# A change to a kernel

A Trainium2 kernel in raw Bass. Each change is traced through the code before it is run; then its result is given, and at the end why.

## The inputs

From the reference program:

~~~python
kernel_name = 'mk_audio_tower_d2_tok_audfeat2048_r4_163c24'
~~~

The reference program's inputs, by name, type and shape:

~~~text
x: float32 [64, 375, 64]
L0_tok_W: float32 [1024, 512]
L0_tok_b: float32 [512]
L0_tok_g1: float32 [1024]
L0_tok_b1: float32 [1024]
L0_tok_g2: float32 [512]
L0_tok_b2: float32 [512]
L0_attn_Wq: float32 [512, 2048]
L0_attn_Wk: float32 [512, 1024]
L0_attn_Wv: float32 [512, 1024]
L0_attn_Wg: float32 [512, 8]
L0_attn_Wc: float32 [2048, 512]
L0_attn_bc: float32 [512]
L0_ffn_gate_w: float32 [16, 512]
L0_ffn_expert_bias: float32 [16]
L0_ffn_w_gate: float32 [16, 256, 512]
L0_ffn_w_up: float32 [16, 256, 512]
L0_ffn_w_down: float32 [16, 512, 256]
L0_ffn_sw_gate: float32 [256, 512]
L0_ffn_sw_up: float32 [256, 512]
L0_ffn_sw_down: float32 [512, 256]
L1_attn_Wq: float32 [512, 512]
L1_attn_Wk: float32 [512, 128]
L1_attn_Wv: float32 [512, 128]
L1_attn_Wo: float32 [512, 512]
L1_ffn_w_gate: float32 [2048, 512]
L1_ffn_w_up: float32 [2048, 512]
L1_ffn_w_down: float32 [512, 2048]
~~~

## The kernel

This version passes the check below. Parts that the changes do not touch are left out, as marked.

~~~python
from contextlib import ExitStack
import numpy as np
import concourse.bass as bass
from concourse import mybir
P = 128
SEQS, SL = 64, 23
T = SEQS * SL
NT = (T + P - 1) // P
TP = NT * P
AT = 4 * SL
CW = 4 * AT
CH = T // CW
DIN, D = 1024, 512
KI, KD = DIN // P, D // P
HEADS, REP, DH = 8, 2, 128
# ... lines 16 to 33 left out
WS = 256.0
GATE_OFFSET = 6.906768
AS = 16.0
MAGIC = 12582912.0
NEG = -1.0e30
F32 = mybir.dt.float32
F16 = mybir.dt.float16
# ... lines 41 to 46 left out
ds = bass.ds
def free(n):
    return n + 1
def ready(n):
    return n + 3
class Order:
# ... lines 53 to 64 left out
    def enter(self, i, per):
        self.base, self.per = self.at + self.n, per
        self.at, self.n = self.base + i * per, 0
# ... lines 68 to 70 left out
def pipeline(eng, n, steps, order=None, ordered=0, turns=2, after=None):
# ... lines 72 to 79 left out
        if after and t in after:
# ... lines 81 to 92 left out
        if after and t in after:
            after[t]()
def build(nc, t, out):
    ctx = ExitStack()
    with ctx:
        def sb(name, shape, dt=F32):
            return ctx.enter_context(nc.sbuf_tensor(name, shape, dt))
# ... lines 100 to 113 left out
        tok = sb("tok", [P, NT])
# ... lines 115 to 117 left out
        tab_e = sb("tab_e", [P, RT], I32)
        tab_end = sb("tab_end", [P, EXP], I32)
        slot = sb("slot", [P, NT, TOPK], U32)
# ... lines 121 to 128 stand in the diff
        sinT = sb("sinT", [P, CW])
        bcol = sb("bcol", [P, KD])
        ebias = sb("ebias", [P, EXP])
        gst = sb("gst", [P, KD, HEADS + EXP])
        gw = [sb(f"gw_{x}", [P, KD, HEADS + EXP], F16) for x in ("hi", "lo")]
# ... lines 134 to 163 left out
        fT = nT[0][:].rearrange("p a b -> p (a b)")[:, 0:2 * FF].bitcast(BF16).rearrange("p (x a b) -> p x a b", x=2, b=P)
        qi = nT[1][:].rearrange("p a b -> p (a b)").bitcast(BF16).rearrange("p (k d) -> p k d", d=D)
        og, sgl = [st_a[:, x * 1024:(x + 1) * 1024].rearrange("p (a b) -> p a b", a=2) for x in range(2)]
# ... lines 167 to 173 stand in the diff
                return {n: c.enter_context(nc.sbuf_tensor(n, s, d)) for n, s, d in specs}
        A = phase([("xt", [P, 2, DIN], F32), ("xh", [P, 2, DIN], F32), ("g1", [P, KI], F32), ("g1s", [P, KI], F32),
                   ("b1", [P, KI], F32), ("b1b", [P, KI, P], F32), ("bst", [P, 6, 2, 6], F32), ("mv", [P, 6, 2], F32),
                   ("nb", [P, 6], F32), ("tb", [P, D], F32), ("g2", [P, D], F32), ("b2", [P, D], F32),
# ... lines 178 to 188 stand in the diff
            DG = {n: c.enter_context(nc.sbuf_tensor(n, s, d)) for n, s, d in [
                ("qw", [P, 3, 8192], BF16)]}
            Q = phase([("rt", [P, 8, NT, EXP], F32), ("m8", [P, NT, 8], F32), ("need", [P, NT], F32),
                       ("xg", [P, 4, XW], F16), ("xT", [P, 2, 8, P], F16), ("hh", [P, 2, 2, FI], F16),
                       ("hT", [P, 2, 4, P], F16), ("yt", [P, 4, D], F32), ("Mh", [P, NT + 1, EXP], F16),
                       ("s0", [P, EXP], F32), ("s1", [P, EXP], F32), ("s2", [P, EXP], F32), ("s3", [P, EXP, EXP], F32),
                       ("tj", [P, NT, TOPK], F32), ("rj", [P, NT, TOPK], F32), ("te", [P, RT], F32), ("ix", [P, RT], F32)])
            wo = [c.enter_context(nc.sbuf_tensor(f"wo_{x}", [P, KD, D], F16)) for x in ("hi", "lo")]
            Fm = phase([("qraw", [P, 5, CW], F32), ("qs", [P, 5, CW], F32), ("qp", [P, 16, J4, 32], F32), ("kr", [P, CW], F32),
# ... lines 198 to 212 left out
        def sems(prefix, names):
            return [sem(f"{prefix}_{x}") for x in names.split()]
        consts_in = sem("consts_in")
        rows_in, first_in = sem("rows_in"), sem("first_in")
        ones_set = sem("ones_set")
        x_in = sems("x_in", "0 1")
        wt_in = sems("wt_in", "0 1")
# ... lines 220 to 224 left out
        passed = sem("passed")
# ... lines 226 to 228 left out
        a_norm, a_tr, a_hi, a_lo = sems("a", "norm tr hi lo")
        a_sx, a_gb, a_tb, a_tw = sems("a", "sx gb tb tw")
        a_mm, a_h = sems("a", "mm h")
        ln_bs, ln_st, ln_nr, ln_tr, ln_hi, ln_lo = sems("ln", "bs st nr tr hi lo")
        ln_sh = sem("ln_sh")
        g_mm, g_ln, g_lg, g_cum = sems("gate", "mm ln log cum")
        b_pj, b_ev = sems("b", "pj ev")
# ... lines 236 to 242 stand in the diff
        q_in, q_abs, q_sum, q_tot = sems("q", "in abs sum tot")
        t_in, t_done = sems("t_in", "0 1"), sem("t_done")
        r_mm, r_exp, r_done = sems("r", "mm exp done")
        es_in, es_hi, es_lo, es_out = sems("es", "in hi lo out")
        xs = sem("xs")
        ring = sems("ring", "0 1 2 3")
        RING_H = 16 * (NT // 4) + 16
        xg_in = sems("xg_in", "0 1 2 3")
        SLOTS_IN = [16 * len(range(x, RT, 4)) for x in range(4)]
        m_xt, m_xe, m_gu, m_sg, m_t, m_hi, m_lo, m_ht, m_he, m_dn, m_y = sems("m", "xt xe gu sg t hi lo ht he dn y")
        w_up, t_rd = sem("w_up"), sem("t_rd")
        y_out = sems("y_out", "0 1")
        sh_in = xg_in + y_out
        SHARES = SLOTS_IN + [16 * len(range(x, RT, 2)) for x in range(2)]
        wr_in = sems("wr_in", "0 1 2")
        init_out, cw_out = sem("init_out"), sem("cw_out")
        f_pj, f_ev, f_sh, f_cos, f_rope = sems("f", "pj ev sh cos rope")
        f_mk, f_sc, f_sb, f_ex, f_s, f_pad = sems("f", "mk sc sb ex s pad")
        f_pt, f_pe, f_av, f_hi, f_lo = sems("f", "pt pe av hi lo")
        w_mm, w_h, w_n, w_sq, w_am, w_r, w_q, w_tr, w_ev = sems("w", "mm h n sq am r q tr ev")
        x_gu, x_dq, x_sg, x_t, x_sq, x_am, x_q, x_tr, x_ev, x_dn, x_og = sems("x", "gu dq sg t sq am q tr ev dn og")
        out_st = sems("out_st", "0 1")
        block = ctx.enter_context(nc.Block())
        @block.sync
        def _(sp):
# ... lines 268 to 277 left out
            sp.dma_start(ident[:], t["ident"]).then_inc(first_in, 16)
            for j in range(2):
                sp.dma_start(A["xt"][:, j, :], t["x"][j]).then_inc(x_in[j], 16)
                sp.dma_start(wt_st[j], t["wt"][j]).then_inc(wt_in[j], 16)
            for x in ("tb", "g2", "b2"):
# ... lines 283 to 290 stand in the diff
                sp.dma_start(dst[:], t[src]).then_inc(consts_in, 16)
            sp.dma_start(ltri[:].rearrange("p a b -> p (a b)"), t["ltri"]).then_inc(consts_in, 16)
# ... lines 293 to 299 left out
            unit_a(0)
            sp.wait_ge(ones_set, 4)
# ... lines 302 to 311 stand in the diff
                    sp.dma_start(wq_st[:, m, :], t["ffq"][m, i]).then_inc(q_in, 16)
                sp.wait_ge(wa_lo, i + 1)
                unit_a(i + 1)
# ... lines 315 to 321 stand in the diff
            sp.wait_ge(wa_lo, HEADS)
            unit_a(HEADS)
            sp.wait_ge(wb_lo, HEADS)
            unit_b(HEADS)
            for k in range(NT):
                sp.wait_ge(xs, ready(k))
                sp.dma_start(xrow[1 + k * P:1 + (k + 1) * P, 0:D], xr[:, k % 4, :].bitcast(U32)).then_inc(ring[k % 4], 16)
            sp.wait_ge(es_out, 16 * EXP)
            sp.wait_ge(c_tr, ready(NT - 1))
# ... lines 331 to 351 left out
            with sp.Fori(0, NT // 2 - 1) as i:
                for p in range(2):
                    k = 2 * i + p
                    sp.wait_ge(x_og, k + 2)
                    sp.dma_start(out[ds(k * P, P), :], og[:, p, :]).then_inc(out_st[p], 16)
# ... lines 357 to 450 left out
        def _(act):
            act.sem_inc(ln_nr, 2)
            act.sem_inc(b_ev, 2)
# ... lines 454 to 461 left out
            def unit_a_hi(n, used=None, count=0):
                act.wait_ge(wa_in, 16 * (n + 1))
                if used is not None:
                    act.wait_ge(used, count)
                nc.scalar.activation(wa[0][:].rearrange("p a b -> p (a b)"), st_a[:], ACT.Copy, scale=WS).then_inc(wa_hi, 1)
            def unit_b_hi(n, used=None, count=0):
# ... lines 468 to 470 left out
                nc.scalar.activation(wb[0][:].rearrange("p a b -> p (a b)"), st_b[:], ACT.Copy, scale=WS).then_inc(wb_hi, 1)
            def ln_norm(use, k, p):
                act.wait_ge(ln_tr, free(use * NT + k))
                nc.scalar.activation(nrm[:, p, :], h[:, ds(k, 1), :].rearrange("p a b -> p (a b)"), ACT.Identity,
                                     bias=nb12[:, ds(k, 1)], scale=rt_out[:, ds(k, 1)]).then_inc(ln_nr, 1)
            def ln_high(n, k, bank):
                act.wait_ge(ln_tr, ready(n))
                nc.scalar.activation(nT[0][:, :, ds(k * P, P)],
                                     ps[:, bank, :].rearrange("p (a b) -> p a b", a=KD), ACT.Copy).then_inc(ln_hi, 1)
            def tok_weights():
                for j in range(2):
                    act.wait_ge(wt_in[j], 16)
                    act.wait_ge(a_gb, 1)
                    for b in range(4):
# ... lines 485 to 491 stand in the diff
                for j in range(2):
                    act.wait_ge(a_tr, 2 * k + j + 1)
                    nc.scalar.activation(A["xT_hi"][:, p, 4 * j:4 * j + 4, :],
                                         ps[:, j, :].rearrange("p (a b) -> p a b", a=4), ACT.Copy).then_inc(a_hi, 1)
            def x_norm(k, p, half):
                act.wait_ge(a_sx, k + 1)
                nc.scalar.activation(A["xh"][:, p, :], A["xt"][:, p, :], ACT.Identity, bias=A["nb"][:, p:p + 1],
                                     scale=rt_out[:, p:p + 1]).then_inc(a_norm, 1)
            def h_norm(k, p, half):
                act.wait_ge(ln_st, k + 1)
                act.wait_ge(ln_tr, free(k))
                nc.scalar.activation(nrm[:, p, :], h[:, ds(k, 1), :].rearrange("p a b -> p (a b)"), ACT.Identity,
                                     bias=A["nb"][:, 4 + p:5 + p], scale=rt_out[:, 4 + p:5 + p]).then_inc(ln_nr, 1)
            def biased(b0, b1):
                act.wait_ge(ones_set, 3)
                for blk in range(b0, b1):
                    nc.scalar.activation(big[:, blk, :], big[:, blk, :], ACT.Identity,
                                         bias=bcol[:, blk:blk + 1]).then_inc(acc_set, 1)
            pipeline(act, NT, [(1, tok_high), (4, lambda k, p, half: ln_high(k, k, 4 + p)), (0, x_norm), (3, h_norm)],
                     after={0: tok_weights, NT: lambda: biased(0, 2), NT + 1: lambda: biased(2, KD), NT + 2: lambda: unit_a_hi(0)})
            act.wait_ge(g_mm, 2)
            nc.scalar.activation(B["lt"][0:AT, 1, :], B["lt"][0:AT, 1, :], ACT.Exp, scale=-1.0).then_inc(g_ln, 1)
            act.wait_ge(g_ln, 1)
            nc.scalar.activation(B["lt"][0:AT, 1, :], B["lt"][0:AT, 1, :], ACT.Ln, bias=1.0).then_inc(g_ln, 1)
# ... lines 516 to 540 stand in the diff
                            act.wait_ge(q_sum, i + 1)
                        nc.scalar.activation(wq_st[:, c - 1, :], wq_st[:, c - 1, :], ACT.Abs,
# ... lines 543 to 558 stand in the diff
                act.wait_ge(xs, free(k))
                nc.scalar.activation(nrm[:, p % 2, :], h[:, ds(k, 1), :].rearrange("p a b -> p (a b)"), ACT.Identity,
                                     bias=nb12[:, ds(k, 1)], scale=rt_out[:, ds(k, 1)]).then_inc(ln_nr, 1)
            def row_high(k, p, half):
                act.wait_ge(ln_tr, ready(NT + k))
                nc.scalar.activation(nT[0][:, :, ds(k * P, P)],
                                     ps[:, 2 + p, 0:256].bitcast(F16).rearrange("p (a b) -> p a b", a=KD), ACT.Copy).then_inc(ln_hi, 1)
            pipeline(act, NT, [(0, row_norm), (2, row_high)], turns=4, after={3: lambda: act.wait_ge(ln_sh, 2)})
            act.wait_ge(r_mm, NT)
            nc.scalar.activation(Q["rt"][:, 0], ps[:, 0, 0:NT * EXP].rearrange("p (a b) -> p a b", a=NT), ACT.Exp,
                                 scale=-1.0 / WS).then_inc(r_exp, 1)
            def slots_turned(v, p):
                act.wait_ge(m_xt, v - SF + 1)
                nc.scalar.activation(Q["xT"][:, p].rearrange("p a b -> p (a b)"), ps[:, p, :].bitcast(F16), ACT.Copy).then_inc(m_xe, 1)
            def hidden_turned(v, p):
                act.wait_ge(m_ht, v + 1)
                nc.scalar.activation(Q["hT"][:, p].rearrange("p a b -> p (a b)"), ps[:, 4 + p, 0:256].bitcast(F16), ACT.Copy).then_inc(m_he, 1)
            def gate(v, p):
                act.wait_ge(m_gu, v + 1)
                act.wait_ge(m_t, free(v))
                nc.scalar.activation(sgt[:, p, :], ps[:, 2 + p, 0:FI], ACT.Silu, scale=1.0 / WS).then_inc(m_sg, 1)
                act.wait_ge(m_t, ready(v))
                nc.scalar.activation(Q["hh"][:, p, 0, :], ht, ACT.Copy).then_inc(m_hi, 1)
# ... lines 582 to 610 left out
            def moved(c, j):
                act.wait_ge(f_pj, 6 * c + j + 1)
                if j == 5:
                    if c > 1:
                        act.wait_ge(f_av, c - 1)
                    nc.scalar.activation(Fm["V1"][:, c % 2].rearrange("p a d -> p (a d)"), ps[:, 7, :], ACT.Copy,
                                         scale=AS / WS).then_inc(f_ev, 1)
# ... lines 618 to 696 left out
            def gated(k, p, half):
                def silu(f):
# ... lines 699 to 702 left out
                    nc.scalar.activation(sgl[:, f % 2, :], ps[:, 2 * (f % 2), :], ACT.Silu,
                                         scale=Gm["dqe"][:, p, 0:1]).then_inc(x_sg, 1)
# ... lines 705 to 722 left out
        def _(pe):
# ... lines 724 to 748 left out
            def tok_mm(k, p, half):
                pe.wait_ge(wt_lo, 2)
                pe.wait_ge(a_lo, 2 * k + 4)
                pe.wait_ge(a_h, free(k))
# ... lines 753 to 768 left out
            def gate_logits(a0, a1):
                pe.wait_ge(ln_lo, ready((a1 * AT - 1) // P))
                pe.wait_ge(gw_lo, 1)
                for a in range(a0, a1):
                    for b in range(KD):
                        x = [nT[0][:, b, a * AT:(a + 1) * AT], nT[1][:, b, a * AT:(a + 1) * AT]]
                        ins = split3(ps[0:AT, 6, a * HEADS:(a + 1) * HEADS], x,
                                     [gw[0][:, b, 0:HEADS], gw[1][:, b, 0:HEADS]], b == 0, b == KD - 1)
                return ins
            pipeline(pe, NT, [(1, tok_turn), (4, lambda k, p, half: ln_turn(k, p, 4 + p)), (2, tok_mm)],
# ... lines 779 to 787 stand in the diff
                                     [wb[x][:, r, blk * P:(blk + 1) * P] for x in range(2)],
                                     [B["yT_hi"][:, r, :], B["yT_lo"][:, r, :]], r == 0, r == REP - 1)
                    ins.then_inc(b_wc, 1)
            def head_project(g, c, j):
                pe.wait_ge(b_ev, free(5 * g + j))
                cols = slice(c * CW, (c + 1) * CW)
                for b in range(KD):
                    ins = split3(ps[:, j % 2, 0:CW], [wa[x][:, b, j * P:(j + 1) * P] for x in range(2)],
                                 [nT[x][:, b, cols] for x in range(2)], b == 0, b == KD - 1)
                ins.then_inc(b_pj, 1)
            def head(i, last):
                for c in range(CH):
                    g = CH * i + c
# ... lines 801 to 858 stand in the diff
            head(HEADS - 1, True)
            pe.wait_ge(q_sum, HEADS + 1)
            nc.tensor.matmul(ps[:, 0, 0:3], ones[:], asum[:], start=True, stop=True).then_inc(q_tot, 1)
            def route(k, p, half):
                pe.wait_ge(ln_lo, ready(NT + k))
                for b in range(KD):
                    ins = split3(ps[:, 0, ds(k * EXP, EXP)], [nT[x][:, b, ds(k * P, P)] for x in range(2)],
                                 [gw[x][:, b, HEADS:] for x in range(2)], b == 0, b == KD - 1)
                ins.then_inc(r_mm, 1)
            def c_turn(k, p, half):
                pe.wait_ge(c_h, free(k))
# ... lines 870 to 872 left out
            pe.wait_ge(b_acc, 4 * CH * HEADS + 2)
            for k in range(NT):
                c_turn(k, k % 2, k // 2)
            def row_turn(k, p, half):
                pe.wait_ge(xs, ready(k))
# ... lines 878 to 1037 left out
            def weighted(c):
                pe.wait_ge(f_ev, 6 * c + 7)
                if c + 1 < CH:
                    pe.wait_ge(f_sb, c + 2)
                else:
                    pe.wait_ge(f_lo, 4 * c)
                for w in range(4):
                    pe.wait_ge(f_pe, ready(4 * c + w))
                    for j in range(4):
                        r = slice(32 * j, 32 * j + 32)
                        for g in range(G4):
                            d = slice(HD * g, HD * (g + 1))
                            ins = nc.tensor.matmul(ps[d, 2 + j, w * AT:(w + 1) * AT].rearrange("p (a t) -> p a t", a=J4),
                                                   Fm["V1"][r, c % 2, w, d],
                                                   PT[r, w, g].rearrange("p (a t) -> p a t", a=J4)[:, :, 0:SL], start=True, stop=True)
                ins.then_inc(f_av, 1)
# ... lines 1054 to 1132 left out
        def _(dve):
# ... lines 1134 to 1159 left out
            def row(k):
# ... lines 1161 to 1211 left out
            def shift(kind, done, sem_out):
# ... lines 1213 to 1228 left out
            def x_low(j):
                def step(k, p, half):
                    dve.wait_ge(a_hi, 2 * k + j + 1)
                    V.tensor_tensor(A["xT_lo"][:, p, 4 * j:4 * j + 4, :], ps[:, j, :].rearrange("p (a b) -> p a b", a=4),
                                    A["xT_hi"][:, p, 4 * j:4 * j + 4, :], ALU.subtract).then_inc(a_lo, 1)
                return step
            def z_stats(k, p, half):
                dve.wait_ge(a_mm, ready(k))
# ... lines 1237 to 1248 left out
            def h_stats(k, p, half):
                order.until(at["h"])
                at[2] = order.mark(stats(row(k), 2, p, 0))
            def h_moments(k, p, half):
                moments(2, p, 1, rh_ask, 1e-5)
            pipeline(dve, NT, [(3, z_stats), (0, x_stats(0)), (3, z_moments), (0, x_stats(1)), (0, x_moments), (3, z_scaled),
# ... lines 1255 to 1261 stand in the diff
            dve.wait_ge(g_mm, 1)
# ... lines 1263 to 1280 stand in the diff
                                           ALU.add).then_inc(b_acc, 1)
            def expert_lo(e, x):
                if x == 0:
                    dve.wait_ge(es_hi, e + 1)
# ... lines 1285 to 1331 stand in the diff
                order(V.tensor_tensor(asum[:], asum[:], apart[:], ALU.add))
                dve.sem_inc(q_sum, 1)
                accumulate(g, c)
                order.leave(HEADS)
            unit_b_lo(HEADS)
# ... lines 1337 to 1340 left out
            def c_add(k, p, half):
                dve.wait_ge(c_tr, ready(k))
                V.tensor_tensor(row(k), ps[:, 2 + p, :], row(k), ALU.add).then_inc(c_h, 1)
            def c_stats(k, p, half):
                dve.wait_ge(c_h, k + 3)
                dve.sem_inc(passed, 1)
# ... lines 1347 to 1358 left out
            def row_split(k, p, half):
                dve.wait_ge(ln_nr, ready(NT + k))
# ... lines 1361 to 1363 left out
                V.tensor_tensor(xr[:, p, D:2 * D], nrm[:, p % 2, :], xr[:, p, 0:D], ALU.subtract).then_inc(xs, 1)
            def row_low(k, p, half):
                dve.wait_ge(ln_hi, NT + k + 1)
                V.tensor_copy(nT[1][:, :, ds(k * P, P)],
                              ps[:, 2 + p, 256:512].bitcast(F16).rearrange("p (a b) -> p a b", a=KD)).then_inc(ln_lo, 1)
# ... lines 1369 to 1387 left out
            def choose_last():
                src, dst = eq, ca
                for x in (1, 2, 4, 8):
                    V.tensor_copy(dst[:, :, 0:x], src[:, :, 0:x])
                    order(V.tensor_tensor(dst[:, :, x:], src[:, :, x:], src[:, :, 0:EXP - x], ALU.add))
                    src, dst = dst, (cb if dst is ca else ca)
# ... lines 1394 to 1463 left out
                V.tensor_scalar(Q["yt"][:, x, :], ps[:, 6 + p, :], 1.0 / (WS * AS), None, ALU.mult).then_inc(m_y, 1)
# ... lines 1465 to 1487 left out
            def ternary(i, u):
# ... lines 1489 to 1491 left out
                scale = wsc8[:].rearrange("p m b -> p (m b)")[:, ds(q, 1)]
# ... lines 1493 to 1571 left out
            def centred(c, lows=()):
                S = Sc[c % 2]
                dve.wait_ge(f_sc, c + 1)
                src = ps[:, 2:6, 0:CW].rearrange("p g (h s) -> p g h s", s=SL)
# ... lines 1576 to 1662 left out
            def row_scales(n, k0, k1):
                dve.wait_ge(w_am, k1)
                dve.wait_ge(rq_done, n + 1)
                sm = [Gm["sm"][:, x, k0:k1] for x in range(3)]
# ... lines 1667 to 1671 left out
            def quantize(k, p, half):
                src = xn[:, ds(k, 1), :].rearrange("p a b -> p (a b)")
                V.tensor_scalar(src, src, Gm["sm"][:, 2, ds(k, 1)], MAGIC, ALU.mult, ALU.add).then_inc(w_r, 1)
            def integers(k, p, half):
                dve.wait_ge(w_r, k + 1)
                V.tensor_scalar(qi[:, ds(k, 1), :].rearrange("p a b -> p (a b)"), xn[:, ds(k, 1), :].rearrange("p a b -> p (a b)"), MAGIC, 127.0,
                                ALU.subtract, ALU.min).then_inc(w_q, 1)
# ... lines 1679 to 1688 left out
            def chunk_max(f):
                def step(k, p, half):
                    dve.wait_ge(x_t, ready(4 * k + f))
# ... lines 1692 to 1706 left out
            def f_integers(k, p, half):
                dve.wait_ge(x_tr, 2 * k + 2)
                V.tensor_scalar(fi[:], ff[:, p, :], MAGIC, 127.0, ALU.subtract, ALU.min).then_inc(x_q, 1)
            def finish(k, p, half):
                dve.wait_ge(x_dn, ready(k))
# ... lines 1712 to 1718 left out
def constants():
    pos = np.arange(AT) % SL
# ... lines 1721 to 1728 stand in the diff
    sin = np.tile(np.sin(ang), (1, 2)).astype(np.float32)
    sin[:, :HD // 2] *= -1.0
    lane = np.arange(P) % HD
    p = np.arange(CW) % SL
    one = np.ones((P, 1), np.float32)
    lower = np.tril(np.ones((EXP, EXP), np.float32))
# ... lines 1735 to 1741 stand in the diff
    from concourse.bass_utils import run_bass_kernel_spmd
    f = {k: np.asarray(v) for k, v in inp.items()}
    def kmaj(w):
        return w.reshape(w.shape[0] // P, P, w.shape[1]).transpose(1, 0, 2)
    x = np.zeros((TP, DIN), np.float32)
    x[:T] = f["x"][:, :SL * 16].reshape(T, DIN)
# ... lines 1748 to 1788 left out
~~~

## The check

Each version is built for the chip and then run in the instruction-level simulator with its race detector on. The run must end, and the outputs must be finite and agree with the reference within bounds. A version can fail by a data race, a semaphore race, a deadlock, NaN or inf, wrong values, a read of memory that it has not written, or a refusal by the build. The simulator fills memory that was never written with NaN and refuses most reads of bytes that still belong to an earlier tile. The race detector takes semaphore waits and drains, with what follows from them, as order. Queue order serves between TensorE's matmuls and transposes, except in the row-tile case below; on another engine it does not order a compute instruction's write after an earlier compute instruction's read, whatever the distance. It also counts as data races, when nothing orders them, two engines on one PSUM bank and 32-partition quadrant, reads included; two matmuls from different row tiles of one tiling mode into one bank and quadrant; and two Pool instructions in which different Q7 cores both read or both write the same 16 partitions, the cores being counted from each operand's start partition. A wait on an engine's compute instruction covers its earlier compute instructions. Most reads of SBUF or PSUM bytes last written under another tensor's name are refused, padding included.

## Change 1, to the kernel above

~~~diff
--- before.py
+++ after.py
@@ -121,8 +121,9 @@
         ident = sb("ident", [P, P])
         identb = sb("identb", [P, P], BF16)
         ones = sb("ones", [P, P])
-        tri = sb("tri", [P, AT])
-        mask = sb("mask", [P, AT])
+        tri = sb("tri", [P, 4, 32])
+        mask = sb("mask", [P, SL])
+        eps_row = sb("eps_row", [P, 1])
         mask1 = sb("mask1", [P, SL])
         maskb = sb("maskb", [P, CW], BF16)
         cosT = sb("cosT", [P, CW])
@@ -167,7 +168,7 @@
         ps = ctx.enter_context(nc.psum_tensor("ps", [P, 8, 512], F32))
         wsp = nc.dram_tensor("wsp", (EXP, P, 2 * EW), F16, kind="Internal").ap()
         xrow = nc.dram_tensor("xrow", (ROWS, XW // 2), U32, kind="Internal").ap()
-        lgd = nc.dram_tensor("lgd", (HEADS, T), F32, kind="Internal").ap()
+        lgd = nc.dram_tensor("lgd", (4, HEADS * 16, SL), F32, kind="Internal").ap()
         yslot = nc.dram_tensor("yslot", (RT * P, D), F32, kind="Internal").ap()
         def phase(specs):
             with ExitStack() as c:
@@ -178,11 +179,12 @@
                    ("wt_hi", [P, KI, D], F16), ("wt_lo", [P, KI, D], F16), ("z", [P, 2, D], F32), ("tbh", [1, 2, D], F16),
                    ("xT_hi", [P, 2, KI, P], F16), ("xT_lo", [P, 2, KI, P], F16)])
         B = phase([("lg", [P, HEADS, 16], F32), ("LG", [P, HEADS, 16], F32), ("lt", [P, 3, 128], F32),
-                   ("LGh", [P, 16], F32),
-                   ("qk", [P, 4, CW], F32), ("v1", [P, 4, DH + 1], F32), ("gr", [P, T], F32), ("lgt", [P, AT], F32),
-                   ("gt", [P, 4, AT], F32), ("E", [P, 4, AT], F32), ("sq", [P, 2, 2, REP, AT], F32),
-                   ("a", [P, 2, 2, REP, AT], F32), ("rn", [P, 2, 2, REP], F32),
-                   ("yn", [P, 2, 2, REP, DH], F32), ("yT_hi", [P, REP, CW], F16),
+                   ("LGh", [P, 16], F32), ("blk", [P, P], F32),
+                   ("q", [P, REP, CW], F32), ("kp", [P, 16, 32], F32), ("vp", [P, 16, 32], F32), ("v1", [P, 4, DH], F32),
+                   ("gr", [P, 16, SL], F32), ("lgt", [P, AT], F32),
+                   ("gt", [P, 4, SL], F32), ("E", [P, AT], F32), ("sq", [P, REP, AT], F32),
+                   ("a", [P, REP, AT], F32), ("rs", [P, REP, AT], F32), ("room", [P, 4668], F32),
+                   ("yT_hi", [P, REP, CW], F16),
                    ("yT_lo", [P, REP, CW], F16),
                    ("we_st", [P, EW], F32), ("we_sp", [P, 2 * EW], F16)])
         with ExitStack() as c:
@@ -236,7 +238,7 @@
         b_g, b_gr, b_E = sems("b", "g gr E")
         gr_in = sem("gr_in")
         b_sc, b_sq, b_a = sems("b", "sc sq a")
-        b_av, b_yn, b_yt = sems("b", "av yn yt")
+        b_sm, b_av = sems("b", "sm av")
         b_hi, b_lo = sems("b", "hi lo")
         acc_set, b_wc, b_acc = sem("acc_set"), sem("b_wc"), sem("b_acc")
         c_tr, c_h = sems("c", "tr h")
@@ -283,8 +285,9 @@
                 sp.dma_start(A[x][:], t[x].rearrange("(a n) -> a n", a=1).broadcast_to([P, D])).then_inc(rows_in, 16)
             for dst, src in ((cosT, "cos"), (sinT, "sin"), (gst, "gst"), (bcol, "bcol")):
                 sp.dma_start(dst[:], t[src]).then_inc(consts_in, 16)
-            sp.dma_start(tri[0:AT, :], t["tri"]).then_inc(consts_in, 16)
-            sp.dma_start(mask[0:AT, :], t["mask"]).then_inc(consts_in, 16)
+            sp.dma_start(tri[0:AT].rearrange("p a b -> p (a b)"), t["tri"]).then_inc(consts_in, 16)
+            for dst, src in ((mask, "mask"), (eps_row, "eps_row")):
+                sp.dma_start(dst[:], t[src]).then_inc(consts_in, 16)
             sp.dma_start(mask1[:], t["mask1"]).then_inc(consts_in, 16)
             sp.dma_start(ebias[:], t["ebias"].rearrange("(a n) -> a n", a=1).broadcast_to([P, EXP])).then_inc(consts_in, 16)
             for dst, src in ((tris, "tris"), (iota, "iota"), (tok, "tok"), (spare, "spare")):
@@ -302,10 +305,14 @@
             sp.dma_start(xrow[1 + TP:ROWS, :], zero.bitcast(U32)).then_inc(init_out, 16)
             sp.wait_ge(init_out, 16)
             sp.wait_ge(g_lg, 2)
-            sp.dma_start(lgd.rearrange("h (a p) -> (h a) p", p=AT), B["lgt"][:, :]).then_inc(init_out, 16)
+            sp.dma_start(lgd.rearrange("q n s -> n q s"), B["lgt"][:].rearrange("p (q s) -> p q s", q=4)).then_inc(init_out, 16)
             sp.wait_ge(init_out, 32)
-            sp.dma_start(B["gr"][0:AT], lgd[0:1, :].broadcast_to([AT, T])).then_inc(gr_in, 16)
-            sp.wait_ge(gr_in, 16)
+            def gates_spread(head):
+                for q in range(4):
+                    sp.dma_start(B["gr"][32 * q:32 * q + SL].rearrange("p a s -> p (a s)"),
+                                 lgd[q].rearrange("(h a) s -> h (a s)", h=HEADS)[head, :].broadcast_to([SL, AT * 4])).then_inc(gr_in, 16)
+            gates_spread(slice(0, 1))
+            sp.wait_ge(gr_in, 64)
             with sp.Fori(0, HEADS - 1) as i:
                 sp.wait_ge(q_abs, 3 * i + 1)
                 for m in range(3):
@@ -315,7 +322,7 @@
                 sp.wait_ge(wb_lo, i + 1)
                 unit_b(i + 1)
                 sp.wait_ge(b_gr, i + 1)
-                sp.dma_start(B["gr"][0:AT], lgd[ds(i + 1, 1), :].broadcast_to([AT, T])).then_inc(gr_in, 16)
+                gates_spread(ds(i + 1, 1))
             sp.wait_ge(q_abs, 3 * HEADS - 2)
             for m in range(3):
                 sp.dma_start(wq_st[:, m, :], t["ffq"][m, HEADS - 1]).then_inc(q_in, 16)
@@ -485,7 +492,7 @@
                         ins = nc.scalar.activation(A["wt_hi"][:, 4 * j + b, :], wt_st[j][:, b * D:(b + 1) * D],
                                                    ACT.Identity, scale=A["g1s"][:, 4 * j + b:4 * j + b + 1])
                     ins.then_inc(wt_hi, 1)
-                act.wait_ge(consts_in, 16 * 13)
+                act.wait_ge(consts_in, 16 * 14)
                 nc.scalar.activation(gw[0][:], gst[:], ACT.Copy, scale=WS).then_inc(wt_hi, 1)
             def tok_high(k, p, half):
                 act.wait_ge(a_mm, free(k))
@@ -516,25 +523,29 @@
             oh = B["yT_hi"]
             def head_moved(g, c, j):
                 act.wait_ge(b_pj, 4 * g + j + 1)
-                nc.scalar.activation(B["qk"][:, j, :], ps[:, j % 2, 0:CW], ACT.Copy,
-                                     scale=(AS if j == 3 else 1.0) / WS).then_inc(b_ev, 1)
+                if j < REP:
+                    nc.scalar.activation(B["q"][:, j, :], ps[:, j % 2, 0:CW], ACT.Copy, scale=1.0 / WS).then_inc(b_ev, 1)
+                else:
+                    nc.scalar.activation(B["kp" if j == 2 else "vp"][:, :, 0:SL], ps[:, j % 2, 0:CW].rearrange("p (w s) -> p w s", s=SL),
+                                         ACT.Copy, scale=(AS if j == 3 else 1.0) / WS).then_inc(b_ev, 1)
             def expert_hi(e):
                 act.wait_ge(es_in, 16 * (e + 1))
                 nc.scalar.activation(B["we_sp"][:, 0:EW], B["we_st"][:], ACT.Copy, scale=WS).then_inc(es_hi, 1)
+            act.wait_ge(g_lg, 1)
             with act.Fori(0, HEADS) as i:
                 for c in range(CH):
                     g = CH * i + c
                     for j in range(1 if c == 1 else 0, 4):
                         head_moved(g, c, j)
                     act.wait_ge(b_g, g + 1)
-                    nc.scalar.activation(B["E"][0:AT], B["gt"][0:AT], ACT.Exp).then_inc(b_E, 1)
-                    for j in range(2):
-                        act.wait_ge(b_sc, 3 * g + j + 1)
-                        nc.scalar.activation(B["sq"][0:AT, j].rearrange("p a r t -> p (a r t)"), ps[0:AT, 2 + j, 0:2 * REP * AT],
-                                             ACT.Square, scale=float(DH) ** -0.5).then_inc(b_sq, 1)
-                    act.wait_ge(b_sc, 3 * g + 3)
-                    nc.scalar.activation(B["v1"][0:AT, :, 0:DH],
-                                         ps[0:AT, 1, :].rearrange("p (a b) -> p a b", a=4), ACT.Copy).then_inc(b_ev, 1)
+                    nc.scalar.activation(B["E"][:], B["gt"][:].rearrange("p a s -> p (a s)"), ACT.Exp).then_inc(b_E, 1)
+                    act.wait_ge(b_sc, 2 * g + 1)
+                    nc.scalar.activation(B["sq"][:].rearrange("p r x -> p (r x)"), ps[:, 2, REP * AT:2 * REP * AT],
+                                         ACT.Square, scale=float(DH) ** -0.5).then_inc(b_sq, 1)
+                    act.wait_ge(b_sc, 2 * g + 2)
+                    nc.scalar.activation(B["v1"][:].rearrange("p a d -> p (a d)"), ps[:, 1, :], ACT.Copy).then_inc(b_ev, 1)
+                    if c == CH - 1:
+                        unit_a_hi(i + 1, b_pj, 4 * CH * (i + 1))
                     if c:
                         if c == 1:
                             act.wait_ge(q_in, 48 * (i + 1))
@@ -543,16 +554,15 @@
                                              accum_out=apart[:, c - 1:c]).then_inc(q_abs, 1)
                     if c == 0:
                         unit_b_hi(i, b_wc, 4 * CH * i + 1)
-                    if c == CH - 1:
-                        unit_a_hi(i + 1, b_pj, 4 * CH * (i + 1))
                     if c in (1, 3):
                         expert_hi(2 * i + c // 2)
                     if c == 0:
                         head_moved(g + 1, 1, 0)
-                    for j in range(2):
-                        act.wait_ge(b_yt, 2 * g + j + 1)
-                        nc.scalar.activation(oh[:, :, j * 2 * AT:(j + 1) * 2 * AT],
-                                             ps[:, 2 + j, 0:CW].rearrange("p (r t) -> p r t", r=REP), ACT.Copy).then_inc(b_hi, 1)
+                    act.wait_ge(b_av, g + 1)
+                    for r in range(REP):
+                        nc.scalar.activation(oh[:, r, :].rearrange("p (a q s) -> p q a s", a=4, q=4),
+                                             ps[:, 2:6, r * AT:(r + 1) * AT].rearrange("p q (a s) -> p q a s", a=4),
+                                             ACT.Copy).then_inc(b_hi, 1)
             unit_b_hi(HEADS, b_wc, 4 * CH * HEADS + 1)
             act.wait_ge(ln_sh, 1)
             def row_norm(k, p, half):
@@ -779,9 +789,9 @@
                      after={0: tok_shift, NT + 1: lambda: gate_logits(0, 5), NT + 2: lambda: gate_logits(5, 10),
                             NT + 3: lambda: gate_logits(10, 13)})
             gate_logits(13, T // AT).then_inc(g_mm, 1)
-            def out_proj(g, c):
+            def out_proj(g, c, blks=range(4)):
                 pe.wait_ge(b_lo, 2 * g + 4)
-                for blk in range(4):
+                for blk in blks:
                     pe.wait_ge(b_acc, free(4 * g + blk))
                     for r in range(REP):
                         ins = split3(ps[:, 6 + blk % 2, 0:CW],
@@ -801,58 +811,55 @@
                     for j in range((2, 2, 1, 1)[c], 4):
                         head_project(g, c, j)
                     pe.wait_ge(b_ev, ready(5 * g + 2))
-                    for j in range(2):
-                        pe.wait_ge(b_lo, free(2 * g + j))
-                        for a in range(2):
-                            tok = slice((2 * j + a) * AT, (2 * j + a + 1) * AT)
-                            ins = nc.tensor.matmul(ps[0:AT, 2 + j, a * REP * AT:(a + 1) * REP * AT],
-                                                   B["qk"][:, 2, tok], B["qk"][:, 0:2, tok], start=True, stop=True)
-                        ins.then_inc(b_sc, 1)
+                    for a in range(4):
+                        for q in range(4):
+                            n = 4 * a + q
+                            out = ps[32 * q:32 * q + 32, 2, REP * AT:2 * REP * AT].rearrange("p (r a s) -> p r a s", r=REP, a=4)
+                            ins = nc.tensor.matmul(out[:, :, a, :], B["kp"][:, n, :], B["q"][:, :, n * SL:(n + 1) * SL],
+                                                   start=True, stop=True)
+                    ins.then_inc(b_sc, 1)
                     pe.wait_ge(b_ev, ready(5 * g + 3))
                     for a in range(4):
-                        ins = nc.tensor.transpose(ps[0:AT, 1, a * P:(a + 1) * P], B["qk"][:, 3, a * AT:(a + 1) * AT], ident[:])
+                        ins = nc.tensor.transpose(ps[:, 1, a * P:(a + 1) * P],
+                                                  B["vp"][:, 4 * a:4 * a + 4, :].rearrange("p w s -> p (w s)"), ident[:])
                     ins.then_inc(b_sc, 1)
                     if c == 0:
                         head_project(g + 1, 1, 0)
                     else:
                         if c == 1:
                             pe.wait_ge(wb_lo, i + 1)
-                        out_proj(g - 1, c - 1)
-                    pe.wait_ge(b_ev, ready(5 * g + 4))
-                    for j in range(2):
-                        pe.wait_ge(b_a, 2 * g + j + 1)
-                        if j == 1:
-                            pe.wait_ge(b_acc, 4 * g + 2)
-                        for a in range(2):
-                            for r in range(REP):
-                                ins = nc.tensor.matmul(ps[0:AT, 4 + 2 * j + a, r * (DH + 1):(r + 1) * (DH + 1)],
-                                                       B["a"][0:AT, j, a, r, :], B["v1"][0:AT, 2 * j + a, :],
-                                                       start=True, stop=True)
-                        ins.then_inc(b_av, 1)
+                        out_proj(g - 1, c - 1, (0, 1))
+                    pe.wait_ge(b_a, 2 * g + 1)
+                    nc.tensor.matmul(ps[:, 3, REP * AT:2 * REP * AT], B["blk"][:], B["a"][:].rearrange("p r x -> p (r x)"),
+                                     start=True, stop=True).then_inc(b_sm, 1)
                     if c == 0:
                         head_project(g + 1, 1, 1)
-                    elif c < CH - 1:
+                    else:
+                        out_proj(g - 1, c - 1, (2, 3))
+                    pe.wait_ge(b_ev, ready(5 * g + 4))
+                    pe.wait_ge(b_a, 2 * g + 2)
+                    pe.wait_ge(b_lo, free(2 * g + 1))
+                    for a in range(4):
+                        for q in range(4):
+                            w = slice(32 * q, 32 * q + 32)
+                            ins = nc.tensor.matmul(ps[:, 2 + q, 0:REP * AT].rearrange("p (r a s) -> p r a s", r=REP, a=4)[:, :, a, :],
+                                                   B["v1"][w, a, :], B["a"][w, :, a * SL:(a + 1) * SL], start=True, stop=True)
+                    ins.then_inc(b_av, 1)
+                    if 0 < c < CH - 1:
                         head_project(g + 1, c + 1, 0)
-                    elif not last:
+                    elif c == CH - 1 and not last:
                         pe.wait_ge(wa_lo, i + 2)
                         head_project(g + 1, 0, 0)
-                    for j in range(2):
-                        pe.wait_ge(b_yn, 2 * g + j + 1)
-                        for r in range(REP):
-                            for a in range(2):
-                                ins = nc.tensor.transpose(ps[:, 2 + j, (2 * r + a) * AT:(2 * r + a + 1) * AT],
-                                                          B["yn"][0:AT, j, a, r, :], ident[0:AT, 0:AT])
-                        ins.then_inc(b_yt, 1)
                 if not last:
                     head_project(g + 1, 0, 1)
                 out_proj(g, c)
             pe.wait_ge(wa_lo, 1)
             head_project(0, 0, 0)
             pe.wait_ge(g_lg, 1)
-            nc.tensor.matmul(ps[0:AT, 7, 0:16 * HEADS], tri[0:AT, :], B["lg"][0:AT].rearrange("p a b -> p (a b)"),
+            nc.tensor.matmul(ps[:, 7, 0:16 * HEADS], tri[0:AT].rearrange("p a b -> p (a b)"), B["lg"][0:AT].rearrange("p a b -> p (a b)"),
                              start=True, stop=True)
-            nc.tensor.matmul(ps[:, 6, 0:AT], B["lg"][0:AT].rearrange("p a b -> p (a b)"), tri[0:AT, :],
-                             start=True, stop=True).then_inc(g_cum, 1)
+            nc.tensor.matmul(ps[:, 6, 0:AT].rearrange("p (q s) -> p q s", q=4), B["lg"][0:AT].rearrange("p a b -> p (a b)"),
+                             tri[0:AT, :, 0:SL], start=True, stop=True).then_inc(g_cum, 1)
             head_project(0, 0, 1)
             with pe.Fori(0, HEADS - 1) as i:
                 head(i, False)
@@ -1255,7 +1262,7 @@
                                (0, shift(0, rx_done, a_sx)), (3, h_row), (1, x_low(0)), (3, h_stats), (1, x_low(1)),
                                (3, h_moments), (4, lambda k, p, half: ln_low(k, k, 4 + p)), (3, shift(2, rh_done, ln_st))],
                      order, 8, after={0: tok_weights, 1: tok_bias, NT + 2: lambda: unit_a_lo(0)})
-            dve.wait_ge(consts_in, 16 * 13)
+            dve.wait_ge(consts_in, 16 * 14)
             dve.wait_ge(first_in, 48)
             order(V.tensor_copy(identb[:], ident[:]))
             order(V.tensor_copy(identh[:], ident[:]))
@@ -1263,18 +1270,24 @@
             lt = B["lt"]
             order(V.tensor_scalar(lt[0:AT, 0, :], ps[0:AT, 6, 0:128], 1.0 / WS, GATE_OFFSET, ALU.mult, ALU.add))
             V.scalar_tensor_tensor(lt[0:AT, 1, :], lt[0:AT, 0, :], -1.0, lt[0:AT, 0, :], ALU.mult, ALU.max).then_inc(g_mm, 1)
+            order(V.memset(B["kp"][:], 0.0))
+            order(V.memset(B["vp"][:], 0.0))
+            order(V.memset(B["gr"][:], 0.0))
+            order(V.memset(B["blk"][:], 0.0))
+            for q in range(4):
+                ins = V.memset(B["blk"][32 * q:32 * q + 32, 32 * q:32 * q + 32], 1.0)
+            order(ins)
             dve.wait_ge(g_ln, 2)
             V.scalar_tensor_tensor(B["lg"][0:AT], lt[0:AT, 0, :].rearrange("p (a h) -> p h a", h=HEADS), 0.0,
                                    lt[0:AT, 1, :].rearrange("p (a h) -> p h a", h=HEADS), ALU.min,
                                    ALU.subtract).then_inc(g_lg, 1)
             dve.wait_ge(g_cum, 1)
             V.tensor_copy(B["lgt"][:], ps[:, 6, 0:AT]).then_inc(g_lg, 1)
-            order(V.tensor_copy(B["LG"][0:AT].rearrange("p a b -> p (a b)"), ps[0:AT, 7, 0:128]))
-            order(V.memset(B["v1"][:, :, DH:DH + 1], 1.0))
+            order(V.tensor_copy(B["LG"][:].rearrange("p a b -> p (a b)"), ps[:, 7, 0:128]))
             order(V.memset(asum[:], 0.0))
             dve.wait_ge(acc_set, KD)
-            def accumulate(g, c):
-                for blk in range(4):
+            def accumulate(g, c, blks=range(4)):
+                for blk in blks:
                     dve.wait_ge(b_wc, 4 * g + blk + 2)
                     acc = big[:, blk, c * CW:(c + 1) * CW]
                     V.scalar_tensor_tensor(acc, ps[:, 6 + blk % 2, 0:CW], 1.0 / (WS * AS), acc, ALU.mult,
@@ -1285,47 +1298,45 @@
                 cols = slice(x * 1024, (x + 1) * 1024)
                 split_lo(B["we_sp"][:, EW + x * 1024:EW + (x + 1) * 1024], B["we_st"][:, cols], B["we_sp"][:, cols], es_lo)
             with dve.Fori(0, HEADS) as i:
-                order.enter(i, 1 + CH * 5 + 1)
-                order(V.tensor_copy(B["LGh"][0:AT], B["LG"][0:AT, ds(i, 1), :].rearrange("p a b -> p (a b)")))
+                order.enter(i, 1 + CH * 2 + 1)
+                order(V.tensor_copy(B["LGh"][:], B["LG"][:, ds(i, 1), :].rearrange("p a b -> p (a b)")))
                 for c in range(CH):
                     g = CH * i + c
                     if c == 0:
-                        dve.wait_ge(gr_in, 16 * (i + 1))
+                        dve.wait_ge(gr_in, 64 * (i + 1))
                         dve.sem_inc(passed, 1)
-                    order(V.tensor_tensor(B["gt"][0:AT], B["gr"][0:AT, c * CW:(c + 1) * CW].rearrange("p (a t) -> p a t", a=4),
-                                          B["LGh"][0:AT, 4 * c:4 * c + 4].unsqueeze(2).broadcast_to([AT, 4, AT]), ALU.subtract))
+                    order(V.tensor_tensor(B["gt"][:], B["gr"][:, 4 * c:4 * c + 4, :],
+                                          B["LGh"][:, 4 * c:4 * c + 4].unsqueeze(2).broadcast_to([P, 4, SL]), ALU.subtract))
                     if c == CH - 1:
                         dve.sem_inc(b_gr, 1)
-                    V.tensor_tensor(B["gt"][0:AT], B["gt"][0:AT], mask[0:AT].unsqueeze(1).broadcast_to([AT, 4, AT]),
+                    V.tensor_tensor(B["gt"][:], B["gt"][:], mask[:].unsqueeze(1).broadcast_to([P, 4, SL]),
                                     ALU.add).then_inc(b_g, 1)
                     dve.wait_ge(b_E, g + 1)
-                    for j in range(2):
-                        dve.wait_ge(b_sq, 2 * g + j + 1)
-                        V.tensor_tensor(B["a"][0:AT, j], B["sq"][0:AT, j],
-                                        B["E"][0:AT, 2 * j:2 * j + 2].unsqueeze(2).broadcast_to([AT, 2, REP, AT]),
-                                        ALU.mult).then_inc(b_a, 1)
+                    dve.wait_ge(b_sq, g + 1)
+                    V.scalar_tensor_tensor(B["a"][:], B["sq"][:], eps_row[:, 0:1], B["E"][:].unsqueeze(1).broadcast_to([P, REP, AT]),
+                                           ALU.add, ALU.mult).then_inc(b_a, 1)
                     if c:
-                        accumulate(g - 1, c - 1)
+                        accumulate(g - 1, c - 1, (0,))
+                    dve.wait_ge(b_sm, g + 1)
+                    dve.sem_inc(passed, 1)
+                    order(V.reciprocal(B["rs"][:].rearrange("p r x -> p (r x)"), ps[:, 3, REP * AT:2 * REP * AT]))
+                    V.tensor_tensor(B["a"][:], B["a"][:], B["rs"][:], ALU.mult).then_inc(b_a, 1)
+                    if c:
+                        accumulate(g - 1, c - 1, (1,))
                     else:
                         unit_b_lo(i)
                     if c == CH - 1:
                         unit_a_lo(i + 1)
+                    if c:
+                        accumulate(g - 1, c - 1, (2, 3))
                     if c % 2:
                         expert_lo(2 * i + c // 2, 0)
-                    for j in range(2):
-                        dve.wait_ge(b_av, 2 * g + j + 1)
-                        y = ps[0:AT, 4 + 2 * j:6 + 2 * j, 0:REP * (DH + 1)].rearrange("p a (r d) -> p a r d", r=REP)
-                        order(V.tensor_scalar(B["rn"][0:AT, j], y[:, :, :, DH], 1e-6, None, ALU.add))
-                        order(V.reciprocal(B["rn"][0:AT, j], B["rn"][0:AT, j]))
-                        V.tensor_tensor(B["yn"][0:AT, j], y[:, :, :, 0:DH],
-                                        B["rn"][0:AT, j].unsqueeze(3).broadcast_to([AT, 2, REP, DH]), ALU.mult).then_inc(b_yn, 1)
-                    if c % 2:
                         expert_lo(2 * i + c // 2, 1)
-                    for j in range(2):
-                        dve.wait_ge(b_hi, 2 * g + j + 1)
-                        V.tensor_tensor(B["yT_lo"][:, :, j * 2 * AT:(j + 1) * 2 * AT],
-                                        ps[:, 2 + j, 0:CW].rearrange("p (r t) -> p r t", r=REP),
-                                        B["yT_hi"][:, :, j * 2 * AT:(j + 1) * 2 * AT], ALU.subtract).then_inc(b_lo, 1)
+                    for r in range(REP):
+                        dve.wait_ge(b_hi, 2 * g + r + 1)
+                        V.tensor_tensor(B["yT_lo"][:, r, :].rearrange("p (a q s) -> p q a s", a=4, q=4),
+                                        ps[:, 2:6, r * AT:(r + 1) * AT].rearrange("p q (a s) -> p q a s", a=4),
+                                        B["yT_hi"][:, r, :].rearrange("p (a q s) -> p q a s", a=4, q=4), ALU.subtract).then_inc(b_lo, 1)
                     if c % 2:
                         expert_lo(2 * i + c // 2, 2)
                 dve.wait_ge(q_abs, 3 * i + 4)
@@ -1721,8 +1732,10 @@
     seq = np.arange(AT) // SL
     same = seq[:, None] == seq[None, :]
     causal = same & (pos[:, None] <= pos[None, :])
-    tri = causal.astype(np.float32)
-    mask = np.where(causal, 0.0, NEG).astype(np.float32)
+    tri = np.zeros((AT, 4, 32), np.float32)
+    tri[:, :, :SL] = causal.reshape(AT, 4, SL)
+    row = np.arange(P) % 32
+    mask = np.where((row[:, None] <= np.arange(SL)[None, :]) | (row[:, None] >= SL), 0.0, NEG).astype(np.float32)
     inv = np.power(np.float32(10000.0), np.float32(-2.0) * np.arange(HD // 2, dtype=np.float32) / np.float32(HD))
     ang = np.arange(SL, dtype=np.float32)[:, None] * inv[None, :].astype(np.float32)
     cos = np.tile(np.cos(ang), (1, 2)).astype(np.float32)
@@ -1735,7 +1748,8 @@
     return dict(tris=np.triu(np.ones((P, P), np.float16), 1), iota=np.ones((P, 1), np.float16) * np.arange(P + 1, dtype=np.float16),
                 tok=(np.arange(P)[:, None] + P * np.arange(NT)[None, :] + 1).astype(np.float32),
                 spare=(np.arange(P)[:, None] + 1 + TP).astype(np.float32), ltri=one * lower.reshape(1, EXP * EXP),
-                ident=np.eye(P, dtype=np.float32), tri=tri, mask=mask, mask1=np.where(np.arange(SL)[None, :] <= lane[:, None], 0.0, NEG).astype(np.float32),
+                ident=np.eye(P, dtype=np.float32), tri=tri.reshape(AT, P), mask=mask,
+                eps_row=np.where(row == SL, 1e-6, 0.0).astype(np.float32)[:, None], mask1=np.where(np.arange(SL)[None, :] <= lane[:, None], 0.0, NEG).astype(np.float32),
                 cos=np.ascontiguousarray(cos[p][:, lane].T), sin=np.ascontiguousarray(sin[p][:, lane].T))
 def kernel(**inp):
     import concourse.bacc as bacc
~~~

### Trace

1. Hunks in order.
- SBUF: `tri` becomes [P,4,32], `mask` [P,SL], new `eps_row`.
- `lgd` becomes (4,128,23).
- Phase B: new `blk`, `q`, `kp`, `vp`, `rs`, `room`; `v1`, `gr`, `gt`, `E`, `sq`, `a` reshaped; `qk`, `rn`, `yn` removed.
- Semaphores: `b_sm` added; `b_yn`, `b_yt` removed.
- SP: one more `consts_in` load; new `lgd` layout; `gates_spread` issues four DMAs on `gr_in`.
- SP loop: `gates_spread(ds(i + 1, 1))`.
- ACT: `consts_in` 14; `head_moved` writes `q`, `kp`, `vp`; new `g_lg` wait; Square from bank 2; `unit_a_hi` earlier; `oh` copies from banks 2:6.
- PE: `out_proj` split by `blks`; scores into bank 2, sums into bank 3, values into banks 2..5; gate matmuls reshaped.
- DVE: `consts_in` 14; memsets; `accumulate` split; reciprocal from bank 3; `yT_lo` per r.
- Host: `tri`, `mask`, `eps_row`.

2. Counts. AT=92, CW=368, CH=4. The `consts_in` loads go from 13 to 14 on both waiters. Per chunk g: `b_sc` +2 (waits 2g+1, 2g+2), `b_sq` +1, `b_a` +2, `b_sm` +1, `b_av` +1, `b_hi` +2, `b_lo` +2, `b_ev` +5. `order` calls per head: `LGh`, then per chunk subtract and reciprocal, then `asum`: 1+8+1, equal to `1 + CH * 2 + 1`. All agree.

3. `gr_in`. The wait is for 64(i+1), the full count of four DMAs. The next four are issued after `b_gr` ≥ i+1, which DVE raises after the ordered last read of `gr` (c=3) and after its own wait for 64(i+1). Two batches are never in flight together. The first batch follows `sp.wait_ge(g_lg, 2)`, which is raised after the `gr` memset.

4. First writers. DMAs fill rows 32q..32q+22 of `gr`; the pad rows come from the memset. ACT writes `kp`/`vp` columns 0:23 only after `act.wait_ge(g_lg, 1)`, raised after the ordered memsets. `blk` is zeroed in order, then four disjoint blocks at partitions 0/32/64/96 are set. `LG` gets all 128 rows, since `tri` now has 128 columns. Could the memsets hit phase A bytes still in use? They follow `dve.wait_ge(g_mm, 1)`, the last gate matmul, which waited `ln_lo` for tile 11, the end of the token pipeline. ACT's `biased` touches `big` and `bcol` only. The gate buffer `lt` is written at the same point. SP's zero source for `xrow` is defined in left-out lines. Phase B growth: about 19 KiB of `room` offsets removed buffers; the total cannot be formed.

5. Deadlock, g=1 (c=1). PE: scores, transposes, `wb_lo` ≥ 1, blocks 0,1 (`b_lo` ≥ 4, `b_acc` ≥ 1, 2, with start count 2 as `4 * CH * HEADS + 2` implies), `b_a` ≥ 3, sum, block 2 needing `b_acc` ≥ 3, block 3 needing 4. DVE: first `a`, accumulate 0 (`b_acc`=3), `b_sm`, second `a`, accumulate 1 (`b_acc`=4), then 2,3. No cycle. At c=3, DVE `unit_a_lo(i+1)` precedes accumulate 2,3; ACT's `unit_a_hi` needs `b_pj` 16(i+1), met at this chunk's projections. PE block 3 needs only accumulate 1. At c=0, `unit_b_lo(i)` needs ACT's `unit_b_hi`, waiting `b_wc` 16i+1, raised before the head began. The last head skips the lookahead.

6. Bank 2, score write of chunk g. The removed block held `pe.wait_ge(b_lo, free(2 * g + j))`. The new scores write columns 184:368 of bank 2, while DVE's `yT_lo` of chunk g-1 reads columns 0:184 of banks 2:6. The Trainium skill (PSUM — Partial Sum Buffer) states that two engines in one bank and quadrant collide even at disjoint columns. What orders the scores after those DVE reads? The only wait directly before is `pe.wait_ge(b_ev, ready(5 * g + 2))`, an ACT count.

7. c=0, g=4i. PE ran `out_proj(g, c)` for chunk g-1 just before, waiting `b_lo` ≥ 2(g-1)+4 = 2g+2. With start count 2, that is both `yT_lo` of g-1. Closed for c=0.

8. c=1, g=1. PE's order after values(0): at c=0 no lookahead follows. Then `head_project(1,1,2)` waits `b_ev` ≥ 8, `head_project(1,1,3)` waits `b_ev` ≥ 9, then `b_ev` ≥ 10. With start count 2, chunk 0 brings `b_ev` to 7; ACT's lookahead `head_moved(1,1,0)` gives 8; j=1 gives 9 and j=2 gives 10. The last two come after ACT's `oh` copies of chunk 0, so ACT's reads of bank 2 are ordered before the scores. DVE's `yT_lo(0)` waits `b_hi` 1, 2 and runs after those copies. Does ACT wait on DVE between them and `head_moved(1,1,2)`? It waits on `b_pj` only. PE's `b_lo` ≥ 4 wait sits in `out_proj(0, 0, (0, 1))`, after the scores and transposes. The other wait, `pe.wait_ge(b_lo, free(2 * g + 1))` = 4, sits before the values, also later. PE's last DVE wait before scores(1) is `b_a` ≥ 2, raised before `yT_lo(0)`. Nothing orders scores(1) in bank 2, all four quadrants, against DVE's reads of bank 2 in `yT_lo(0)`. This is an unordered pair of two engines on one bank and quadrant.

9. c=2 and c=3 repeat it: g=2 has `head_project(2,2,1..3)` with `b_ev` waits only; the latest DVE waits, `b_a` ≥ 4 and `b_lo` ≥ 4, precede `yT_lo(1)`.

10. The evacuation itself. ACT copies r=0 (banks 2:6, columns 0:92), raises `b_hi`=1, then copies r=1 (columns 92:184). DVE waits `b_hi` ≥ 2g+1 = 1 and reads banks 2:6, columns 0:92. Is ACT's r=1 read ordered against it? ACT has no wait between its two copies, and DVE's wait covers the first copy only. The old code kept j=0 in bank 2 and j=1 in bank 3, so the overlap was on different banks. Now ACT and DVE both read banks 2..5 on all partitions, and the check counts reads. This arises at g=0, earlier than step 8, and DVE at c=0 has no expert work to delay it.

11. Remaining accesses. Values(g): row tile q writes bank 2+q, so row tiles keep separate banks; earlier full-array writes in banks 2 and 3 are covered through `b_a` ≥ 2g+2, which follows `b_sq`, `b_sm` and the reciprocal. The sum into bank 3 for c≥1 follows `out_proj`'s `b_lo` wait. DVE's rewrite of `a` follows `b_hi` of g-1, hence `b_av`; the normalising write follows `b_sm`. `gt` is rewritten after `b_E`. ACT's `E` and `sq` writes follow `b_av` of g-1, hence DVE's reads. `v1` likewise.

12. Legality and values. Each DVE instruction has at most one PSUM input; SBUF inputs start at partition 0. Score outputs start at 32q; value operands both start at 32q. `lgd` DMAs end in runs of 23 or 368 elements. Pad keys are zero; pad rows have `gt`=0, so E=1, and row 23 adds 1e-6 to the sum; pad `v1` rows are zero. Sums stay positive, so the reciprocal is finite.

13. Weighing. Counts agree, no cycle is found, first writers exist and values look sound. Two unordered PSUM bank pairs stand, independent of schedule: ACT's r=1 copy against DVE's r=0 subtract in banks 2..5 at g=0, then scores(1) against `yT_lo(0)` in bank 2. The forecast is a data race, met first at the evacuation of chunk 0.

Verdict before the run: it fails with a data race (chance of passing: 4 in 100).

### Result

The version failed with a data race.

~~~text
PsumBankConflict: PSUM bank conflict (core 0): DVE READ(ps) and the earlier Activation READ(ps) both use PSUM bank 2, partitions 0-31, and nothing orders them: the earlier instruction is Activation instruction #87 and engine DVE is only synchronized with Activation instructions through #86.
Prior Instruction I-1515 : ACT Activation out=[dt.float16@yT_hi_set+368:[[736, 128], [23, 4], [92, 4], [1, 23]]] in=[dt.float32@ps_set+1116:[[4096, 128], [512, 4], [1, 92]], 0, 1, 0] func=ActivationFunctionType.Copy  update:S[b_hi]++1
Current Instruction I-9261 : DVE TensorTensor wait:S[b_hi]>=R[DVE_tmp_9258] out=[dt.float16@yT_lo_set:[[736, 128], [23, 4], [92, 4], [1, 23]]] in=[dt.float32@ps_set+1024:[[4096, 128], [512, 4], [1, 92]], dt.float16@yT_hi_set:[[736, 128], [23, 4], [92, 4], [1, 23]]] op=AluOpType.subtract  update:S[b_lo]++1
~~~

## Trying a fix

Step 10 found it: Activation instruction #87 (I-1515, reading from `ps_set+1116`) is the r=1 copy, and DVE's I-9261, reading from `ps_set+1024`, waits only through #86. DVE needs both `b_hi` counts. The scores need step 8's missing `b_lo` wait.

~~~diff
--- before.py
+++ after.py
@@ -812,4 +812,5 @@
                         head_project(g, c, j)
                     pe.wait_ge(b_ev, ready(5 * g + 2))
+                    pe.wait_ge(b_lo, free(2 * g + 1))
                     for a in range(4):
                         for q in range(4):
@@ -839,5 +840,4 @@
                     pe.wait_ge(b_ev, ready(5 * g + 4))
                     pe.wait_ge(b_a, 2 * g + 2)
-                    pe.wait_ge(b_lo, free(2 * g + 1))
                     for a in range(4):
                         for q in range(4):
@@ -1334,5 +1334,5 @@
                         expert_lo(2 * i + c // 2, 1)
                     for r in range(REP):
-                        dve.wait_ge(b_hi, 2 * g + r + 1)
+                        dve.wait_ge(b_hi, 2 * g + 2)
                         V.tensor_tensor(B["yT_lo"][:, r, :].rearrange("p (a q s) -> p q a s", a=4, q=4),
                                         ps[:, 2:6, r * AT:(r + 1) * AT].rearrange("p q (a s) -> p q a s", a=4),
~~~

Both ACT copies now precede both DVE subtractions, and `b_lo` of 2g+2 holds the scores until both subtractions of the chunk before are done. At g=0 the start count 2 satisfies it. Those subtractions need nothing that PE issues after the wait, so no cycle is expected. Counts and space stay the same. What remains is a hidden race where later phases reuse the shifted buffers, or wrong values; both look less likely than a pass. Chance of passing: 80 in 100.

The patched version passed the check.

The run confirms that the patched version builds and passes in the simulator; it was not run on a chip. The patch cures the fault. It gives up the two overlaps that were unordered: DVE's r=0 subtraction no longer runs beside ACT's r=1 copy, and the scores of a chunk no longer run beside the subtractions of the chunk before. The moved `b_lo` wait was not run alone, so it is not proven separately. The start count of 2 that the forecast gives `b_lo` is inferred, since its setting is in no printed line.

## Why change 1 failed

The rule that decides the case comes from the check and the Trainium skill (PSUM — Partial Sum Buffer): two engines on one bank and quadrant collide, reads and disjoint columns included. Before the change, the evacuation was split by bank, `ps[:, 2 + j, 0:CW]`, so ACT's second copy and DVE's first subtraction shared no bank. The same rule calls for `b_lo` ahead of the scores; that second race was not run alone.

The skill states that such a collision raises `PSUM_COLLISION` and mostly gives readers wrong data, so a chip would be expected to report that error and give wrong values when the reads overlap (not run).

The trace in hindsight. Step 10 decided it, and step 13 ranked its pair first. Step 8 has a false clause: `yT_lo(0)` does not run wholly after both ACT copies, since its r=0 subtract waits only for `b_hi` ≥ 1, as step 10 then says. Step 8 also passes over PE's `b_lo` ≥ 2 wait, which follows `b_a` ≥ 2 and which the start count already meets, so its finding stands. In step 4, `room` is 4668 float32, which is 18,672 bytes or 18.2 KiB, not about 19. Nor is it fully offset: the removed and reshaped buffers, less the other new ones, free 12,784 bytes per partition, so the listed buffers of phase B grow by 5,888 bytes.

The second fault of steps 8 and 9 is absent from the patched version, which places the `b_lo` wait before the scores. Steps 5 and 7 inferred start counts of 2 for `b_acc` and `b_lo`, whose setting is not printed, while the start count that step 8 uses for `b_ev` is printed as `act.sem_inc(b_ev, 2)`. Step 4 left the zero source and the space total open; the result settles that the version builds. The patched version supports the counts of step 2 and the values of step 12 in the simulator only.

To carry over. When a PSUM evacuation is pipelined between ScalarE and VectorE in pieces, list the banks each piece reads: piece n+1 on one engine may overlap piece n on the other, so the pieces must differ by bank or quadrant, not by column, or waits must order the accesses that share a bank and quadrant, as when the second engine waits for all the pieces. When a TensorE write into a reused bank moves, check that the wait on the bank's last reader still stands before the first write.
